# A change to a kernel

A Trainium2 kernel in raw Bass. Each change is traced through the code before it is run; then its result is given, and at the end why.

## The inputs

From the reference program:

~~~python
kernel_name = 'mk_gps_d2_gnn_r16_015d8a'
~~~

The reference program's inputs, by name, type and shape:

~~~text
x: float32 [6250, 256]
src: int32 [100000]
dst: int32 [100000]
edge_weight: float32 [100000]
L0_gnn_W1: float32 [256, 512]
L0_gnn_b1: float32 [512]
L0_gnn_W2: float32 [512, 256]
L0_gnn_b2: float32 [256]
L0_mix_Wq: float32 [256, 256]
L0_mix_Wk: float32 [256, 256]
L0_mix_Wv: float32 [256, 256]
L0_mix_Wm: float32 [256, 256]
L0_mix_W1: float32 [512, 512]
L0_mix_W2: float32 [512, 256]
L0_mix_g1: float32 [256]
L0_mix_b1: float32 [256]
L0_mix_g2: float32 [256]
L0_mix_b2: float32 [256]
L0_ffn_router_w: float32 [32, 256]
L0_ffn_router_b: float32 [32]
L0_ffn_W1: float32 [32, 256, 64]
L0_ffn_b1: float32 [32, 64]
L0_ffn_W2: float32 [32, 64, 256]
L0_ffn_b2: float32 [32, 256]
L1_gnn_weight: float32 [256, 256]
L1_mix_Wq: float32 [4, 256, 256]
L1_mix_Wk: float32 [4, 256, 256]
L1_mix_Wv: float32 [4, 256, 256]
L1_mix_Wo: float32 [4, 256, 256]
L1_mix_bo: float32 [4, 256]
L1_mix_ln1_g: float32 [4, 256]
L1_mix_ln1_b: float32 [4, 256]
L1_mix_W1: float32 [4, 256, 1024]
L1_mix_b1: float32 [4, 1024]
L1_mix_W2: float32 [4, 1024, 256]
L1_mix_b2: float32 [4, 256]
L1_mix_ln2_g: float32 [4, 256]
L1_mix_ln2_b: float32 [4, 256]
L1_ffn_router_w1: float32 [256, 128]
L1_ffn_router_b1: float32 [128]
L1_ffn_router_w2: float32 [128, 6]
L1_ffn_router_b2: float32 [6]
L1_ffn_expert_w1: float32 [6, 256, 256]
L1_ffn_expert_b1: float32 [6, 256]
L1_ffn_expert_w2: float32 [6, 256, 256]
L1_ffn_expert_b2: float32 [6, 256]
L1_ffn_expert_w3: float32 [6, 256, 256]
L1_ffn_expert_b3: float32 [6, 256]
~~~

## The kernel

This version passes the check below. Parts that the changes do not touch are left out, as marked.

~~~python
from contextlib import ExitStack
import concourse.bass as bass
from concourse import mybir
from concourse.alu_op_type import AluOpType as ALU
F32 = mybir.dt.float32
BF16 = mybir.dt.bfloat16
I32 = mybir.dt.int32
U32 = mybir.dt.uint32
ACT = mybir.ActivationFunctionType
AX = mybir.AxisListType
N, D, E = 6250, 256, 100000
T = 125
NT = N // T
CH = 2 * T
NC = N // CH
NP = (NC + 1) // 2
P = 128
EM = E // P
EC = EM + 1
LAST = E - P * EM
STRIP = 14
# ... lines 22 to 24 left out
NG = (E + NT * (GR - 1)) // GR
NS = 2 * NG
# ... lines 27 to 34 left out
ROUND = 12582912.0
GUESS = 0x5F3759DF
MASKED = 1e30
SECOND = 1024.0
PADDING = 1 << 24
HIGH = (SECOND / 2 - 0.5, 1.0 / SECOND)
# ... lines 41 to 98 left out
class Steps:
    def __init__(self, sem, names, total=NC, base=0):
        self.sem, self.count, self.made = sem, {}, base
# ... lines 102 to 135 left out
class Stages:
    def __init__(self, sem, engine):
        self.sem, self.base, self.names, self.ahead = sem, {}, {}, {}
        self.phase, self.next, self.begun = None, 0, 0
        at = 0
# ... lines 141 to 147 left out
    def done(self, phase, stage, i, s=1):
        names, early = self.names[phase], self.ahead[phase]
        if stage in early:
            if first(i):
                return self.sem, self.base[phase] + 2 * early.index(stage) + s + 1
            i = i - 1
        at = self.base[phase] + 2 * len(early) + 2 * names.index(stage) + s + 1
        return self.sem, i * (2 * len(names)) + at
    def add(self, phase, stage, slots, s=None):
# ... lines 157 to 165 left out
        if stage not in early and len(slots) == 1:
# ... lines 167 to 171 left out
        if stage not in early and len(slots) == 1 and set(names[self.next // 2:]) <= set(early):
# ... lines 173 to 176 left out
    def all(self, phase):
        return self.sem, self.base[phase]
class Transfers:
    def __init__(self, sems, phases):
        self.sems, self.phases = sems, phases
    def done(self, phase, i, s):
        before = self.phases.index(phase) * (NP - s)
        return self.sems[s], 16 * i + 16 * (before + 1)
# ... lines 185 to 217 left out
def first(i):
    return isinstance(i, int) and i == 0
def build(nc, a, out):
    ctx = ExitStack()
    with ctx:
        def sb(name, shape, dt=F32):
            return ctx.enter_context(nc.sbuf_tensor("sb_" + name, shape, dt))
# ... lines 225 to 231 left out
        xT_d, qT_d = (dram(n, [NC, 128, 2 * CH]) for n in ("xT", "qT"))
        sorted_d = [dram(f"sorted{e}", [128 * NS, 2]) for e in range(2)]
# ... lines 234 to 236 left out
        free_all = sb("FREE", [128, NT * (D + 1)])
        SUM = [x[0:T, :].rearrange("p (t n) -> p t n", n=D + 1) for x in (state_all, free_all)]
# ... lines 239 to 245 stand in the diff
        rows = sb("rows", [128, RING, D + 1])
        onehot = work["TM"][:, :, :].rearrange("p s n -> p (s n)")[:, 0:RING * T].rearrange("p (u n) -> p u n", n=T)
        srec = sb("srec", [128, NS, 2])
        row_of = sb("row_of", [128, NS])
        gblk = sb("gblk", [1, 2, NG], I32)
        order = sb("order", [1, NT], I32)
# ... lines 252 to 257 left out
        iota_b = sb("iota_b", [P, NT])
# ... lines 259 to 282 left out
        col_at, at = {}, 0
# ... lines 284 to 308 left out
        PSUMS = bank[6:8]
# ... lines 310 to 323 left out
        KSB, rowC = W1[0:T, 3584:3840], W1[0:T, 3840:4096]
        KD, CN, CNT = (HT[:, 0, 2 * n:2 * n + 2, 0:128] for n in range(3))
        select = W1[0:NEXP, 0:1024].bitcast(BF16)
        OHT = W1[0:NEXP, 1024:1024 + 2 * CH].rearrange("p (s n) -> p s n", s=2)
        OHM = W1[0:NEXP, 1536:1536 + CH].bitcast(BF16).rearrange("p (s n) -> p s n", s=2)
        bexp0 = W1[0:NEXP, 2048:2048 + D]
        flat = [HT[:, s, :, :].rearrange("p b n -> p (b n)") for s in range(2)]
        ZA = [x.rearrange("p (s t n) -> p s t n", s=2, t=2) for x in
              (VT[:, :, :, :, :].rearrange("p s t k n -> p (s t k n)"), flat[1][0:T, 0:4 * (D + 2)])]
# ... lines 333 to 337 left out
        w1_exp = [W1[:, 0:512 * NEXP1].rearrange("p (e k n) -> p e k n", e=NEXP1, k=2)] + [
            free_all[:, 512 * NEXP1 * m:512 * NEXP1 * (m + 1)].rearrange("p (e k n) -> p e k n", e=NEXP1, k=2)
            for m in range(2)]
        bexp1 = W1[0:NEXP1, 512 * NEXP1:512 * NEXP1 + D]
        w1_rh, w1_router = part(W0, 512, 2, 128), part(W0, 768, 1, NEXP1)
        spare, taken = srec[:, :, :].rearrange("p t c -> p (t c)"), [0]
        def carve(n, of=128):
            taken[0] += n
            assert taken[0] <= 2 * NS
# ... lines 347 to 365 left out
        exp_of, in_of = (carve(NX, 1).bitcast(I32) for _ in range(2))
# ... lines 367 to 376 left out
        GW, GX = (free_all[0:T, 1024 * 9 + 8 * NT * n:1024 * 9 + 8 * NT * (n + 1)].rearrange("p (t e) -> p t e", t=NT)
# ... lines 378 to 380 left out
        def xs(n, w=1):
            return free_all[:, n * EC:(n + w) * EC]
        src_i, dst_i, ew = xs(0).bitcast(I32), xs(1).bitcast(I32), xs(2)
        pos = [xs(3).bitcast(U32), free_all[:, 8192:8192 + EC].bitcast(U32)]
        rec = [xs(4, 2), free_all[:, 8192 + EC:8192 + 3 * EC]]
        assert 7 * EC <= 8192
# ... lines 387 to 392 stand in the diff
        def strip(n, w=STRIP + 1):
            at = 8 * EC + 3 * NG + 7 * NT + 128 + NT * (STRIP + 1) * n
# ... lines 395 to 452 left out
        sort_step = sem("sort_step")
# ... lines 454 to 457 left out
        def all_scattered(e):
            return [(scattered[e][h], 16 * ((EC - h + FLYING - 1) // FLYING)) for h in range(FLYING)]
# ... lines 460 to 471 left out
        def hold(engine):
            engine.nop(nofuse=True)
        def enter(engine, phase):
# ... lines 475 to 484 left out
            if phase == "A1.0":
                for steps_done in (c0_pe, c0_act, c0_dve):
                    wait(engine, steps_done.end())
                for sems in (x2_stored, xn1_stored):
                    for j in (NC - 2, NC - 1):
                        wait(engine, moved(sems, j))
        def enter_c1(engine):
# ... lines 492 to 498 left out
            engine.wait_ge(row_free, RING + 2 * NS)
# ... lines 500 to 509 left out
                                "cleared"]}
# ... lines 511 to 523 stand in the diff
        FIRST_FIELDS = FIRST_COUNTED + 4
        FIRST_GROUPED = FIRST_FIELDS + 9
        FIRST_BASED = FIRST_GROUPED + 2
# ... lines 527 to 538 stand in the diff
            if c == (FIRST_COLUMNS, 0)[e]:
                return PLACED_AT[e]
# ... lines 541 to 543 left out
        def _(sp):
# ... lines 545 to 554 left out
            for dst, source in edges:
                sp.dma_start(dst[0:LAST, EM:EC], source[P * EM:E].rearrange("(p c) -> p c", c=1))\
# ... lines 557 to 569 left out
            def load_a0(i, slots):
                for s in slots:
                    if not first(i):
                        wait(sp, dve_done.done("A0", "z", i - 1, s))
                    sp.dma_start(XC[s], tiles(a["x"])[:, bass.ds(4 * i + 2 * s, 2), :])\
                        .then_inc(x_loaded.sems[s], 16)
            def store_a0(i, slots):
                for s in slots:
                    wait(sp, dve_done.done("A0", "z", i, s))
                    sp.dma_start(tiles(xn0_d)[:, bass.ds(4 * i + 2 * s, 2), :], ZT[s])\
                        .then_inc(z_stored.sems[s], 16)
                for s in slots:
                    wait(sp, act_done.done("A0", "zT", i, s))
                    sp.dma_start(xT_d[bass.ds(2 * i + s, 1), :, :].rearrange("u p (k n) -> p (u k) n", k=2), FT[s])\
                        .then_inc(f_stored.sems[s], 16)
                for s in slots:
                    wait(sp, dve_done.done("A0", "q", i, s))
                    sp.dma_start(tiles(q0_d)[:, bass.ds(4 * i + 2 * s, 2), :], QT[s])\
# ... lines 588 to 594 left out
            def load_b0(i, slots):
                for s in slots:
                    if not first(i):
                        wait(sp, pe_done.done("B0", "qT", i - 1, s))
                    sp.dma_start(QT[s], tiles(q0_d)[:, bass.ds(4 * i + 2 * s, 2), :])\
# ... lines 600 to 628 left out
            sp.wait_ge(sort_step, PLACED_AT[0] + BLOCKS[0])
# ... lines 630 to 639 left out
            def store_c0(j, into, source, sems):
                for t, b in enumerate(blocks_of(j)):
                    sp.dma_start(tiles(into)[:, bass.ds(b, 1), :], source[j % 2][:, t:t + 1, :]).then_inc(sems[j % 2], 16)
# ... lines 643 to 645 left out
            for j in range(-1, NC + 1):
# ... lines 647 to 657 left out
                if j == NC - 1:
                    wait(sp, c0_pe.done("g", NC - 1))
                    load_l1(0)
            for n in range(LAYERS):
# ... lines 662 to 677 left out
                def load_b1(i, slots, phase=f"B1.{n}"):
# ... lines 679 to 683 left out
                    if phase == f"B1.{LAYERS - 1}":
                        for s in slots:
                            if not first(i):
                                wait(sp, dve_done.done(phase, "xa", i - 1, s))
                            sp.dma_start(XC[s], tiles(x2_d)[:, bass.ds(4 * i + 2 * s, 2), :]).then_inc(x2_read.sems[s], 16)
# ... lines 689 to 714 left out
            def load_tile(t):
                at = sp.value_load(in_of[0:1, t:t + 1], min_val=0, max_val=NEXP1 * CAP_TILES - 1)
                sp.dma_start(XB[t % XRING].rearrange("p u n -> p (u n)").rearrange("p (t n) -> p t n", t=1),
                             by_tile(zs_d)[:, bass.ds(at, 1), :]).then_inc(tile_loaded[t % XRING], 16)
# ... lines 719 to 734 left out
            sp.wait_ge(out_stored, 16 * NC)
        @block.gpsimd
        def _(pool):
# ... lines 738 to 772 left out
            def scatter(e, c):
                if columns_placed(e, c):
                    pool.wait_ge(sort_step, columns_placed(e, c))
# ... lines 776 to 782 left out
            def gather(e, table, t):
                pool.wait_ge(row_free, e * NS + t + 1)
# ... lines 785 to 816 left out
            pool.wait_ge(row_free, RING + NS)
            pool.dma_start(srec[:], sorted_d[1].rearrange("(p t) c -> p t c", p=128)).then_inc(srec_loaded[1], 16)
            wait(pool, c0_pe.end())
            nc.gpsimd.memset(free_all[0:T, :], 0.0).then_inc(sums_zeroed, 1)
# ... lines 821 to 856 left out
        def _(act):
# ... lines 858 to 912 left out
            def body_c0(j):
# ... lines 914 to 921 left out
                def turned(stage, into):
                    if 0 <= c < NC:
                        wait(act, c0_pe.done(stage, c))
                        move(into[c % 2], pfeat(PC[0])).then_inc(*c0_act.add(stage, c))
# ... lines 926 to 1019 left out
            def relu_tile(t, stage, into, source, m):
                wait(act, x_pe.done(stage, t))
# ... lines 1022 to 1024 left out
                ins.then_inc(*x_act.add(stage, t))
# ... lines 1026 to 1041 left out
        def _(dve):
            def self_wait(phase, stage, i, s=1):
                wait(dve, dve_done.done(phase, stage, i, s))
# ... lines 1045 to 1052 left out
            def norm(phase, i, slots, source, pre="", ready=None):
# ... lines 1054 to 1063 left out
                for s in slots:
                    self_wait(phase, pre + "stats", i, s)
                    for t in range(2):
                        if t == 0:
                            hold(dve)
# ... lines 1069 to 1077 left out
            def normed(s, dst, x, t):
                return nc.vector.tensor_scalar(dst[:, t, :], x[:, t, :], MV[:, s, t, 0:1], RY[:, s, t:t + 1],
                                               ALU.subtract, ALU.mult)
            def state(i, s):
                return XM[:, bass.ds(4 * i + 2 * s, 2), :]
            for x, pad in ((src_i, PADDING), (dst_i, PADDING), (ew, 0.0)):
                nc.vector.memset(x[:, EM:EC], pad).then_inc(edges_padded, 1)
# ... lines 1085 to 1093 left out
            def steps(count):
                count = [count]
                def step(ins):
                    ins.then_inc(sort_step, 1)
                    count[0] += 1
                    dve.wait_ge(sort_step, count[0])
                return step
# ... lines 1101 to 1103 left out
            def blocks_of_keys(step, key):
                step(nc.vector.tensor_copy(keyf, key))
                step(nc.vector.tensor_scalar(blk, keyf, float((T - 1) / 2), 1.0 / T, ALU.subtract, ALU.mult))
                step(nc.vector.tensor_scalar(blk, blk, ROUND, ROUND, ALU.add, ALU.subtract))
            def halves_of_blocks(step):
                step(nc.vector.tensor_scalar(half, blk, 0.5, 0.5, ALU.subtract, ALU.mult))
                step(nc.vector.tensor_scalar(half, half, ROUND, ROUND, ALU.add, ALU.subtract))
                step(nc.vector.scalar_tensor_tensor(odd, half, -2.0, blk, ALU.mult, ALU.add))
# ... lines 1112 to 1126 stand in the diff
                blocks_of_keys(step, src_i)
                nc.vector.scalar_tensor_tensor(f0, blk, float(-T), keyf, ALU.mult, ALU.add).then_inc(lanes_made, 1)
                dve.wait_ge(lanes_made, 1)
                halves_of_blocks(step)
                for k in range(NT // 2):
                    dve.wait_ge(sort_step, FIRST_READY - NT // 2 + max(k - 1, 0))
                    nc.vector.scalar_tensor_tensor((is_b, scan)[k % 2], half, iota_b[:, k:k + 1], step_of,
                                                   ALU.is_equal, ALU.mult, accum_out=packed[:, k:k + 1])\
                        .then_inc(sort_step, 1)
                dve.wait_ge(sort_step, FIRST_READY)
                step = steps(FIRST_READY)
                decode_counts(step)
                step(nc.vector.tensor_copy(scan, dst_i))
                step(nc.vector.scalar_tensor_tensor(f0, scan, 128.0, f0, ALU.mult, ALU.add))
                step(nc.vector.tensor_copy(f1, ew))
                step(nc.vector.memset(tmp, 0.0))
            def decode_counts(step):
                pairs_of = tot.rearrange("p (k u) -> p k u", u=2)
                first_of, second_of = (pairs_of[:, :, u:u + 1].rearrange("p k u -> p (k u)") for u in range(2))
                both_of = packed[:, 0:NT // 2]
# ... lines 1147 to 1159 stand in the diff
                own = strip_is[:, :, 1:STRIP + 1]
                lanes = iota_b[:].rearrange("p (b u) -> p b u", u=1).to_broadcast([P, NT, STRIP])
                for n in range(STRIPS):
                    columns = slice(STRIP * n, STRIP * (n + 1))
                    if n:
                        step(nc.vector.tensor_copy(strip_is[:, :, 0], strip_sums[:, :, STRIP]))
                    else:
                        step(nc.vector.tensor_scalar(strip_is[:, :, 0], base, -1.0, None, ALU.add))
                    step(nc.vector.tensor_tensor(own, blk[:, columns].rearrange("p (u c) -> p u c", u=1)
                                                 .to_broadcast([P, NT, STRIP]), lanes, ALU.is_equal))
                    step(nc.vector.tensor_tensor_scan(strip_sums.rearrange("p b c -> p (b c)"),
                                                      strip_keep.rearrange("p b c -> p (b c)"),
# ... lines 1172 to 1178 stand in the diff
                masks.append(strip_is.rearrange("p b c -> p (b c)")[:, 0:EC - FIRST_COLUMNS])
                counts = [x[:, columns] for x in (scan, lane)]
                done = {}
                def after(*marks):
                    dve.wait_ge(sort_step, max([FIRST_REST] + [done[x] for x in marks if x in done]))
                def mark(ins, *of):
                    ins.then_inc(sort_step, 1)
                    done[of] = FIRST_REST + len(done) + 1
                for b in range(NT + 2):
                    if b < NT:
                        after(("copy", b - 4))
                        mark(nc.vector.tensor_scalar(masks[b % 4], blk[:, columns], iota_b[:, b:b + 1], None, ALU.is_equal),
                             "is", b)
                    if 0 <= b - 1 < NT:
                        after(("is", b - 1), ("copy", b - 3))
                        mark(nc.vector.tensor_tensor_scan(counts[(b - 1) % 2], masks[(b - 1) % 4], tmp[:, columns],
                                                          strip_sums[:, b - 1, STRIP:STRIP + 1], ALU.add, ALU.add),
                             "scan", b - 1)
                    if 0 <= b - 2:
                        after(("scan", b - 2), ("copy", b - 3))
# ... lines 1199 to 1226 stand in the diff
                step(nc.vector.memset(start, 0.0))
                step(nc.vector.tensor_scalar(gr, TOT, *to_groups, ALU.mult, ALU.add))
                step(nc.vector.tensor_scalar(gr, gr, ROUND, ROUND, ALU.add, ALU.subtract))
                step(nc.vector.tensor_scalar(grT[:], TOTT, *to_groups, ALU.mult, ALU.add))
                step(nc.vector.tensor_scalar(grT[:], grT[:], ROUND, ROUND, ALU.add, ALU.subtract))
                step(nc.vector.scalar_tensor_tensor(key_row, gr, 64.0, iota_b[:], ALU.mult, ALU.add))
                step(nc.vector.scalar_tensor_tensor(keyT[:], grT[:], 64.0, iota_p[0:NT, :], ALU.mult, ALU.add))
                step(nc.vector.tensor_scalar(is_lower[0:NT, :], key_row[0:NT, :], keyT[:], None, ALU.is_gt))
                step(nc.vector.tensor_copy(gr_wide, grT[:].to_broadcast([NT, 128])))
# ... lines 1236 to 1261 stand in the diff
                step(nc.vector.tensor_tensor(endT[:], baseT[:], grT[:], ALU.add))
                step(nc.vector.tensor_tensor(endT[:], endT[:], lastT[:], ALU.add))
                step(nc.vector.tensor_scalar(begun, iota_g, baseT[:], None, ALU.is_ge))
                step(nc.vector.scalar_tensor_tensor(within, iota_g, endT[:], begun, ALU.is_ge, ALU.subtract))
                if e == 0:
                    step(nc.vector.tensor_scalar(placed_at[0:NT, :], iota_b[0:NT, :], rankT[:], None, ALU.is_equal))
                dve.wait_ge(sort_sums, 3 * e + 3)
# ... lines 1269 to 1280 stand in the diff
            sort_first_strips()
# ... lines 1282 to 1293 left out
                    normed(s, ZT[s], XC[s], 1).then_inc(*dve_done.add("A0", "z", slots, s))
# ... lines 1295 to 1301 stand in the diff
                        .then_inc(*dve_done.add("A0", "kmin", slots, s))
# ... lines 1303 to 1313 left out
                for s in slots:
# ... lines 1315 to 1317 left out
                    elif not first(i):
# ... lines 1319 to 1325 stand in the diff
                if phase == "A0":
# ... lines 1327 to 1329 left out
                    for k in range(2):
                        ins = nc.vector.scalar_tensor_tensor(CN[:, k, :], CTX[:, k, 0:128], float(N), blocks[:],
# ... lines 1332 to 1343 left out
                nc.vector.memset(RUN[:], LOWEST)
# ... lines 1345 to 1351 stand in the diff
            nc.vector.tensor_tensor(rowB[:], rowB[:], rowC, ALU.add).then_inc(degree_step, 1)
# ... lines 1353 to 1375 left out
            def body_b0(i, slots, after):
                norm("B0", i, slots, lambda s: ptok(PB[s]), ready=lambda s: wait(dve, pe_done.done("B0", "msg", i, s)))
                for s in slots:
                    normed(s, TM[s], ptok(PB[s]), 0)
# ... lines 1380 to 1386 stand in the diff
                    if not first(i):
# ... lines 1388 to 1390 left out
                for s in slots:
# ... lines 1392 to 1398 stand in the diff
                    normed(s, TM[s], ptok(PA[s]), 0)
# ... lines 1400 to 1404 left out
                for s in slots:
                    self_wait("B0", "og", i, s)
# ... lines 1407 to 1415 stand in the diff
            def one_hots(turn):
                dve.wait_ge(row_free, turn * RING + (NS + RING))
                lanes = srec[:, bass.ds(turn * RING, RING), 0:1].to_broadcast([128, RING, T])
                nc.vector.tensor_tensor(onehot, iota_t[:].rearrange("p (u n) -> p u n", u=1).to_broadcast([128, RING, T]),
                                        lanes, ALU.is_equal).then_inc(onehot_made, RING)
            def add_groups(e, turn, g0, g1):
                for g in range(g0, g1):
                    b = dve.value_load(gblk[0:1, e, bass.ds(turn * GROUPS + g, 1)], min_val=0, max_val=NT - 1)
                    dve.wait_ge(row_free, turn * RING + (e * NS + RING + 2 * g + 2))
                    dve.wait_ge(group_added, turn * GROUPS + (e * NG + 2 + g))
                    sums = SUM[e][:, bass.ds(b, 1), :]
# ... lines 1427 to 1438 left out
            def add_sums(phase, i, slots):
                for s in slots:
# ... lines 1441 to 1443 left out
                    nc.vector.tensor_tensor(KT[s], ZT[s], SUM[1][:, bass.ds(4 * i + 2 * s, 2), 0:D], ALU.add)\
                        .then_inc(*dve_done.add(phase, "h", slots, s))
            def take_records(e):
                dve.wait_ge(srec_loaded[e], 16)
                count = [4 * e]
                def step(ins):
                    ins.then_inc(srec_taken, 1)
                    count[0] += 1
                    dve.wait_ge(srec_taken, count[0])
                word = srec[:, :, 0:1].rearrange("p t u -> p (t u)")
                step(nc.vector.tensor_scalar(row_of[:], word, 62.0, 1.0 / 128, ALU.subtract, ALU.mult))
                step(nc.vector.tensor_scalar(row_of[:], row_of[:], ROUND, ROUND, ALU.add, ALU.subtract))
                step(nc.vector.scalar_tensor_tensor(word, row_of[:], -128.0, word, ALU.mult, ALU.add))
                step(nc.vector.tensor_copy(row_of[:].bitcast(U32), row_of[:]))
            def make_one_hots(g):
                for u in range(2 * g, 2 * g + 2):
                    if u < NS:
                        dve.wait_ge(row_free, u + 1)
                        nc.vector.tensor_scalar(onehot[:, u % RING, :], iota_t[:], srec[:, u, 0:1], srec[:, u, 1:2],
                                                ALU.is_equal, ALU.mult).then_inc(onehot_made, 1)
            def add_group(g):
# ... lines 1465 to 1467 left out
                sums = SUM[0][:, bass.ds(b, 1), :]
                nc.vector.tensor_tensor(sums, sums, PSUMS[g % 2][0:T, 0:D + 1].rearrange("p (u n) -> p u n", u=1),
                                        ALU.add).then_inc(group_added, 1)
            def of_block(b):
                return XM[:, bass.ds(b, 1), :].rearrange("p u n -> p (u n)")
            def norm_c0(pre, j, sources):
# ... lines 1474 to 1478 left out
                hold(dve)
# ... lines 1480 to 1490 left out
            def normed_c0(s, t, dst, x):
                return nc.vector.tensor_scalar(dst, x, MV[:, s, t, 0:1], RY[:, s, t:t + 1], ALU.subtract, ALU.mult)
            def body_c0(j):
                c, q = j + 1, j - 1
                chain, ends = 0 <= c < NC, 0 <= q < NC
# ... lines 1496 to 1501 left out
                            make_one_hots(g + LEAD)
# ... lines 1503 to 1508 stand in the diff
                    wait(dve, moved(xn0_loaded, c))
# ... lines 1510 to 1515 left out
                if ends:
                    was = blocks_of(q)
                    wait(dve, c0_pe.done("out", q))
                    if chain:
                        wait(dve, c0_pe.done("hT", c))
                    elif q >= 2:
# ... lines 1522 to 1526 left out
                    wait(dve, c0_dve.done("x2", q))
# ... lines 1528 to 1533 stand in the diff
                        wait(dve, moved(xn1_stored, q - 2))
# ... lines 1535 to 1539 left out
                    hold(dve)
                    norm_c0("p", q, [ZT[s][:, t, :] for t in range(2)])
                    for t in range(2):
# ... lines 1543 to 1549 stand in the diff
                    for t in range(2):
                        ins = nc.vector.tensor_tensor(of_block(at[t]), XC[s][:, t, :], ptok(PC[1])[:, t, :], ALU.add)
                    ins.then_inc(*c0_dve.add("x1", c))
                    wait(dve, c0_dve.done("x1", c))
# ... lines 1554 to 1566 stand in the diff
                                            PC[1][0:T, 0:2 * NEXP].rearrange("p (t e) -> p t e", t=2),
                                            rowR[:].rearrange("p (u e) -> p u e", u=1).to_broadcast([T, 2, NEXP]),
                                            ALU.add).then_inc(*c0_dve.add("logit", c))
                    wait(dve, c0_dve.done("logit", c))
                    hold(dve)
# ... lines 1572 to 1575 left out
                    hold(dve)
# ... lines 1577 to 1582 left out
                    for t in range(2):
                        ins = nc.vector.tensor_scalar(OH[:, s, t, :], iota32[:], IXF[:, s, t, 0:1], None, ALU.is_equal)
                    ins.then_inc(*c0_dve.add("one", c))
                units(7)
                if chain:
# ... lines 1588 to 1592 left out
            take_records(0)
            for g in range(LEAD):
# ... lines 1595 to 1600 stand in the diff
                    def after(stage, i=j):
                        wait(dve, a1_dve[n].done(stage, i))
# ... lines 1603 to 1607 left out
                    if slots:
# ... lines 1609 to 1620 left out
                        nc.vector.tensor_tensor(AL[:], RUN[:], NM[:], ALU.subtract)\
                            .then_inc(*a1_dve[n].add("drop", j))
                    for s in slots_of(j + 1):
                        if j >= 1:
                            wait(dve, a1_pe[n].done("ctx", j - 1))
                        for t in range(2):
                            b = 4 * (j + 1) + 2 * s + t
                            ins = nc.vector.tensor_scalar(ZA[(j + 1) % 2][:, s, t, 0:D], XM[:, b, :], MVA[:, b, 0:1],
                                                          DY[:, b:b + 1], ALU.subtract, ALU.mult)
# ... lines 1630 to 1637 left out
                    for s in slots:
# ... lines 1639 to 1641 left out
                        nc.vector.tensor_tensor(heads(QT[s]), heads(ptok(PA[s])), per_head(s), ALU.subtract)\
# ... lines 1643 to 1685 left out
                def begin_b1(i, slots, phase=f"B1.{n}"):
# ... lines 1687 to 1694 left out
                    norm(phase, i, slots, lambda s: state(i, s),
                         ready=lambda s: (self_wait(phase, "bo", i, s), hold(dve)))
# ... lines 1697 to 1777 left out
            def body_c1(j):
                def made(stage, ins, n=j):
                    ins.then_inc(*c1_dve.add(stage, n))
                    wait(dve, c1_dve.done(stage, n))
# ... lines 1782 to 1837 left out
                if j >= 0:
# ... lines 1839 to 1842 left out
                    wait(dve, c1_pe.done("rank", j))
                    made("at", nc.vector.tensor_tensor(
                        AT[:, 0:n], PSUMS[1][0:T, 0:8 * n].rearrange("p (t e) -> p t e", t=n),
                        CAPS.rearrange("p (u e) -> p u e", u=1).to_broadcast([T, n, 8]), ALU.add))
# ... lines 1847 to 1849 left out
                    made("pos", nc.vector.tensor_reduce(POSF[:, at:at + n], PROD[:, 0:n], AX.X, ALU.add))
                    made("index", nc.vector.tensor_copy(POS[:, at:at + n], POSF[:, at:at + n]))
                    made("add", nc.vector.tensor_reduce(ADD, PAIR[:, 0:n].rearrange("p t e -> p e t"), AX.X, ALU.add))
# ... lines 1853 to 1856 left out
            def step(name, ins):
                ins.then_inc(route_step, 1)
                counts[0] += 1
                assert ROUTE_STEPS[counts[0] - 1] == name
                dve.wait_ge(route_step, counts[0])
# ... lines 1862 to 1885 left out
            def place_results():
                placed_so_far = [0]
                def place(ins):
                    ins.then_inc(y_placed, 1)
                    placed_so_far[0] += 1
                    dve.wait_ge(y_placed, placed_so_far[0])
# ... lines 1892 to 1906 left out
            def take_weights(t, m):
                if t >= 2:
                    wait(dve, x_pe.done("ab"[m], t - 2))
                nc.vector.tensor_copy(WX[m][t % 2].rearrange("p k (u n) -> p u k n", u=1),
                                      w1_exp[m][:, bass.ds(of_tile[t], 1), :, :]).then_inc(*x_dve.add(f"w{m}", t))
            def place_gates():
                def wide8(x):
                    return x.rearrange("p (t u) -> p t u", u=1).to_broadcast([T, NT, 8])
                def place(n, ins):
                    ins.then_inc(gates_placed, 1)
                    dve.wait_ge(gates_placed, n)
# ... lines 1918 to 1923 left out
            for b in range(-2, NX + 1):
# ... lines 1925 to 1927 left out
                if t < NX:
# ... lines 1929 to 1932 left out
                    nc.vector.tensor_copy(BIAS[:, t % XRING], biases[:, :, bass.ds(e, 1), :])\
# ... lines 1934 to 1943 left out
            for j in range(NC):
# ... lines 1945 to 1957 left out
        def _(pe):
# ... lines 1959 to 1980 left out
            def sort_counts(e):
                pe.wait_ge(sort_step, COUNTED_AT[e])
# ... lines 1983 to 1986 left out
                pe.wait_ge(sort_step, GROUPED_AT[e])
                nc.tensor.matmul(PSUMS[1][:, 0:NT], gr_wide, is_lower[0:NT, :], start=True, stop=True)
                nc.tensor.matmul(PSUMS[1][0:NT, 64:65], is_lower[0:NT, :], grT[:], start=True, stop=True)
# ... lines 1990 to 1996 stand in the diff
                                           start=True, stop=True)
                ins.then_inc(sort_sums, 1)
            def sum_groups(e, turn, g0, g1):
                for u in range(2 * g0, 2 * g1):
                    pe.wait_ge(gathered[u], turn * 16 + (16 * (e * NS // RING + 1)))
                    pe.wait_ge(onehot_made, turn * RING + (e * NS + u + 1))
# ... lines 2003 to 2054 left out
            def add_context(dst, s):
                for k in range(2):
                    for t in range(2):
                        ins = nc.tensor.matmul(dst[:, 256 * k:256 * k + 129], KT[s][:, t, 128 * k:128 * k + 128],
                                               VT[:, s, t, k, :], start=(t == 0), stop=(t == 1))
# ... lines 2060 to 2125 left out
            def body_c0(j):
                c = j + 1
                ffn, chain = 0 <= j < NC, 0 <= c < NC
# ... lines 2129 to 2248 left out
            for n in range(LAYERS):
# ... lines 2250 to 2299 left out
                def body_b1(i, slots, after, phase=f"B1.{n}", begin_next=begin_b1):
# ... lines 2301 to 2313 left out
                    def down(p, stage):
                        for s in slots:
# ... lines 2316 to 2318 left out
                            tokens(ptok(PA[s]), HT[:, s], w1_down, 2 * p, 2 * p + 2, p == 0, p == 3)\
                                .then_inc(*pe_done.add(phase, stage, slots, s))
# ... lines 2321 to 2342 left out
            def body_c1(j):
# ... lines 2344 to 2360 left out
                if j >= 0:
                    n = 2 * len_of(j)
                    wait(pe, c1_dve.done("pair", j))
                    rank = PSUMS[1][0:T, 0:8 * n].rearrange("p (t e) -> p t e", t=n)
# ... lines 2365 to 2368 left out
                    nc.tensor.matmul(rank, ones[0:T, 0:T], ACC.rearrange("p (u e) -> p u e", u=1).to_broadcast([T, n, 8]),
                                     start=False, stop=True, skip_group_check=True).then_inc(*c1_pe.add("rank", j))
# ... lines 2371 to 2490 left out
~~~

## The check

Each version is built for the chip and then run in the instruction-level simulator with its race detector on. The run must end, and the outputs must be finite and agree with the reference within bounds. A version can fail by a data race, a semaphore race, a deadlock, NaN or inf, wrong values, a read of memory that it has not written, or a refusal by the build. The simulator fills memory that was never written with NaN and refuses most reads of bytes that still belong to an earlier tile.

## Change 1, to the kernel above

~~~diff
--- before.py
+++ after.py
@@ -239,7 +239,8 @@
         XM = SUM[0][:, :, 0:D]
         MVA = sb("MVA", [T, NT, 2])
         work = {n: sb("work_" + n, [128, 2, 512]) for n in ("XC", "ZT", "QT", "KT", "TM", "FT", "QF")}
-        VT = sb("VT", [T, 2, 2, 2, 129])
+        VT_all = sb("VT", [128, 2, 2, 2, 129])
+        VT = VT_all[0:T, :, :, :, :]
         HT = sb("HT", [128, 2, 8, CH])
         W0 = sb("W0", [128, 2048])
         W1 = sb("W1", [128, 4096])
@@ -387,6 +388,11 @@
         keyf, blk, is_b, scan, rank, start, lane, tmp = (state_all[:, n * EC:(n + 1) * EC] for n in range(8))
         half, odd, step_of = keyf, lane, start
         iota_g, begun, within = (state_all[0:NT, n:n + NG] for n in range(8 * EC, 8 * EC + 3 * NG, NG))
+        blk_kept, at_kept = W1[:, 2304:2304 + EC], W1[:, 2304 + EC:2304 + 2 * EC]
+        kept = free_all[:, 8192 + 3 * EC:8192 + 5 * EC].rearrange("p (n c) -> p n c", n=2)
+        is_kept = [kept[:, n, :] for n in range(2)]
+        counts_kept = [VT_all[:, :, :, :, :].rearrange("p s t k n -> p (s t k n)")[:, 0:EC], free_all[:, 8192:8192 + EC]]
+        base_kept = sb("base_kept", [128, NT])
         tot, gr, key_row, base, packed, is_lower, placed_at = (
             state_all[:, n:n + NT] for n in range(8 * EC + 3 * NG, 8 * EC + 3 * NG + 7 * NT, NT))
         gr_wide = state_all[0:NT, 8 * EC + 3 * NG + 7 * NT:8 * EC + 3 * NG + 7 * NT + 128]
@@ -511,13 +517,6 @@
         def context(phase, step):
             before = sum(len(CONTEXT_STEPS[kind(p)]) for p in CONTEXTS[:CONTEXTS.index(phase)])
             return context_step, before + CONTEXT_STEPS[kind(phase)].index(step) + 1
-        PREPARED = 13
-        RANKED = PREPARED + 2 * NT
-        COUNTED = RANKED + 3
-        DECODED = COUNTED + 6
-        GROUPED = DECODED + 9
-        BASED = GROUPED + 2
-        PLACE = 2 * NT + 6
         BLOCKS = (10, 8)
         FIRST_READY = 7 + NT // 2
         FIRST_COUNTED = FIRST_READY + 3
@@ -527,12 +526,18 @@
         STRIP_STEPS = 5 + 5
         FIRST_REST = FIRST_BASED + STRIP_STEPS * STRIPS
         FIRST_PLACED = FIRST_REST + 3 * NT + 5
-        SORT_BASE = (0, FIRST_PLACED + BLOCKS[0])
-        COUNTED_AT = (FIRST_COUNTED, SORT_BASE[1] + COUNTED)
-        DECODED_AT = (FIRST_FIELDS, SORT_BASE[1] + DECODED)
-        GROUPED_AT = (FIRST_GROUPED, SORT_BASE[1] + GROUPED)
-        PLACED_AT = (FIRST_PLACED, SORT_BASE[1] + BASED + PLACE)
-        SORT_END = PLACED_AT[1] + BLOCKS[1]
+        SECOND_BEGUN = FIRST_PLACED + BLOCKS[0]
+        SECOND_READY = SECOND_BEGUN + 11
+        SECOND_COUNTED = SECOND_READY + NT // 2 + 3
+        SECOND_GROUPED = SECOND_COUNTED + 9
+        SECOND_BASED = SECOND_GROUPED + 3
+        SECOND_KEPT = SECOND_BASED + BLOCKS[1] + 1
+        SECOND_PLACED = SECOND_KEPT + 3 * NT + 5
+        COUNTED_AT = (FIRST_COUNTED, SECOND_COUNTED)
+        DECODED_AT = (FIRST_FIELDS, SECOND_COUNTED)
+        GROUPED_AT = (FIRST_GROUPED, SECOND_GROUPED)
+        BLOCKS_AT = (FIRST_PLACED, SECOND_BASED)
+        PLACED_AT = (FIRST_PLACED, SECOND_PLACED)
         def columns_placed(e, c):
             if e == 0 and c < FIRST_COLUMNS and c % STRIP == 0:
                 return FIRST_BASED + STRIP_STEPS * (c // STRIP + 1)
@@ -1112,15 +1117,44 @@
                 step(nc.vector.tensor_scalar(step_of, odd, SECOND - 1.0, 1.0, ALU.mult, ALU.add))
             def sort_prepare_second():
                 f0, f1 = fields_of(1)
-                step = steps(SORT_BASE[1])
+                step = steps(SECOND_BEGUN)
                 blocks_of_keys(step, dst_i)
                 step(nc.vector.scalar_tensor_tensor(f0, blk, float(-T), keyf, ALU.mult, ALU.add))
                 halves_of_blocks(step)
                 step(nc.vector.tensor_copy(scan, src_i))
                 step(nc.vector.scalar_tensor_tensor(f0, scan, 128.0, f0, ALU.mult, ALU.add))
                 step(nc.vector.memset(f1, 1.0))
-                step(nc.vector.memset(rank, 0.0))
-                step(nc.vector.memset(tmp, 0.0))
+            def sort_second_count(k):
+                dve.wait_ge(sort_step, k + SECOND_READY)
+                nc.vector.scalar_tensor_tensor(is_b, half, iota_b[:, bass.ds(k, 1)], step_of, ALU.is_equal, ALU.mult,
+                                               accum_out=packed[:, bass.ds(k, 1)]).then_inc(sort_step, 1)
+            def sort_second_counted():
+                dve.wait_ge(sort_step, SECOND_COUNTED - 3)
+                decode_counts(steps(SECOND_COUNTED - 3))
+            def sort_second_keep():
+                dve.wait_ge(sort_step, SECOND_KEPT - 1)
+                nc.vector.tensor_copy(blk_kept, blk).then_inc(sort_step, 1)
+            def sort_second_place(c, n):
+                j, stage = n % 2, n // 2
+                b = 2 * c + j
+                before = SECOND_KEPT + 6 * c + n
+                dve.wait_ge(sort_step, before - (0 if n == 5 else 1 if c or n else 0))
+                if stage == 0:
+                    ins = nc.vector.tensor_scalar(is_kept[j], blk_kept, iota_b[:, b:b + 1], None, ALU.is_equal)
+                elif stage == 1:
+                    ins = nc.vector.tensor_tensor_scan(counts_kept[j], is_kept[j], is_kept[j], base_kept[:, b:b + 1],
+                                                       ALU.add, ALU.max)
+                else:
+                    ins = nc.vector.copy_predicated(at_kept, is_kept[j].bitcast(I32), counts_kept[j])
+                ins.then_inc(sort_step, 1)
+            def sort_second_slots():
+                dve.wait_ge(sort_step, SECOND_PLACED - 5)
+                step, at, slot = steps(SECOND_PLACED - 5), at_kept, is_kept[0]
+                step(nc.vector.tensor_scalar(slot, at, 63.5, 1.0 / 128, ALU.subtract, ALU.mult))
+                step(nc.vector.tensor_scalar(slot, slot, ROUND, ROUND, ALU.add, ALU.subtract))
+                step(nc.vector.scalar_tensor_tensor(at, slot, -128.0, at, ALU.mult, ALU.add))
+                step(nc.vector.scalar_tensor_tensor(at, at, float(NS), slot, ALU.mult, ALU.add))
+                step(nc.vector.tensor_copy(pos[1], at))
             def sort_first_counts():
                 f0, f1 = fields_of(0)
                 step = steps(0)
@@ -1147,13 +1181,13 @@
                 step(nc.vector.tensor_scalar(second_of, both_of, *HIGH, ALU.subtract, ALU.mult))
                 step(nc.vector.tensor_scalar(second_of, second_of, ROUND, ROUND, ALU.add, ALU.subtract))
                 step(nc.vector.scalar_tensor_tensor(first_of, second_of, -SECOND, both_of, ALU.mult, ALU.add))
-            def slots_placed(step, e, columns):
+            def slots_placed(step, columns):
                 at, slot = (x[:, columns] for x in (start, lane))
                 step(nc.vector.tensor_scalar(slot, at, 63.5, 1.0 / 128, ALU.subtract, ALU.mult))
                 step(nc.vector.tensor_scalar(slot, slot, ROUND, ROUND, ALU.add, ALU.subtract))
                 step(nc.vector.scalar_tensor_tensor(at, slot, -128.0, at, ALU.mult, ALU.add))
                 step(nc.vector.scalar_tensor_tensor(at, at, float(NS), slot, ALU.mult, ALU.add))
-                step(nc.vector.tensor_copy(pos[e][:, columns], at))
+                step(nc.vector.tensor_copy(pos[0][:, columns], at))
             def sort_first_strips():
                 dve.wait_ge(strip_kept, 2)
                 step = steps(FIRST_BASED)
@@ -1172,7 +1206,7 @@
                                                       strip_is.rearrange("p b c -> p (b c)"), 0.0, ALU.mult, ALU.add))
                     step(nc.vector.tensor_tensor(strip_own, own, strip_sums[:, :, 1:STRIP + 1], ALU.mult))
                     step(nc.vector.tensor_reduce(start[:, columns], strip_own.rearrange("p b c -> p c b"), AX.X, ALU.add))
-                    slots_placed(step, 0, columns)
+                    slots_placed(step, columns)
             def sort_first_rest():
                 columns = slice(FIRST_COLUMNS, EC)
                 masks = [x[:, columns] for x in (is_b, rank, keyf)]
@@ -1199,28 +1233,7 @@
                         mark(nc.vector.copy_predicated(start[:, columns], masks[(b - 2) % 4].bitcast(I32),
                                                        counts[(b - 2) % 2]), "copy", b - 2)
                 dve.wait_ge(sort_step, FIRST_PLACED - 5)
-                slots_placed(steps(FIRST_PLACED - 5), 0, columns)
-            def sort_rank(e, k):
-                before = SORT_BASE[e] + PREPARED
-                dve.wait_ge(sort_step, k * 4 + before)
-                nc.vector.scalar_tensor_tensor(is_b, half, iota_b[:, bass.ds(k, 1)], step_of, ALU.is_equal, ALU.mult)\
-                    .then_inc(sort_step, 1)
-                dve.wait_ge(sort_step, k * 4 + (before + 1))
-                nc.vector.tensor_tensor_scan(scan, is_b, tmp, 0.0, ALU.add, ALU.add).then_inc(sort_step, 1)
-                dve.wait_ge(sort_step, k * 4 + (before + 2))
-                nc.vector.tensor_copy(packed[:, bass.ds(k, 1)], scan[:, EC - 1:EC]).then_inc(sort_step, 1)
-                hold(dve)
-                nc.vector.copy_predicated(rank, is_b.bitcast(I32), scan).then_inc(sort_step, 1)
-            def sort_decode(e):
-                dve.wait_ge(sort_step, SORT_BASE[e] + RANKED)
-                step = steps(SORT_BASE[e] + RANKED)
-                decode_counts(step)
-                step(nc.vector.tensor_scalar(is_b, rank, *HIGH, ALU.subtract, ALU.mult))
-                step(nc.vector.tensor_scalar(is_b, is_b, ROUND, ROUND, ALU.add, ALU.subtract))
-                step(nc.vector.scalar_tensor_tensor(rank, is_b, -SECOND, rank, ALU.mult, ALU.add))
-                step(nc.vector.tensor_tensor(is_b, is_b, rank, ALU.subtract))
-                step(nc.vector.tensor_tensor(is_b, is_b, odd, ALU.mult))
-                step(nc.vector.tensor_tensor(rank, rank, is_b, ALU.add))
+                slots_placed(steps(FIRST_PLACED - 5), columns)
             def sort_groups(e):
                 dve.wait_ge(sort_sums, 3 * e + 1)
                 step = steps(DECODED_AT[e])
@@ -1236,26 +1249,10 @@
                 dve.wait_ge(sort_sums, 3 * e + 2)
                 step(nc.vector.tensor_copy(base, BASE))
                 step(nc.vector.scalar_tensor_tensor(base, base, float(GR), BEFORE, ALU.mult, ALU.add))
-            is_b2 = lane
-            def sort_start(k):
-                before = SORT_BASE[1] + BASED
-                for j, buffer in enumerate((is_b, is_b2)):
-                    dve.wait_ge(sort_step, k * 4 + (before + j - 1))
-                    nc.vector.tensor_scalar(buffer, blk, iota_b[:, bass.ds(2 * k + j, 1)],
-                                            base[:, bass.ds(2 * k + j, 1)], ALU.is_equal, ALU.mult)\
-                        .then_inc(sort_step, 1)
-                for j, buffer in enumerate((is_b, is_b2)):
-                    dve.wait_ge(sort_step, k * 4 + (before + 2 * j + 1))
-                    nc.vector.tensor_tensor(start, start, buffer, ALU.add)\
-                        .then_inc(sort_step, 1)
-            def sort_place_second():
-                begun = SORT_BASE[1] + BASED + 2 * NT
-                dve.wait_ge(sort_step, begun)
-                step = steps(begun)
-                step(nc.vector.scalar_tensor_tensor(start, start, -1.0, rank, ALU.add, ALU.add))
-                slots_placed(step, 1, slice(0, EC))
+                if e == 1:
+                    step(nc.vector.tensor_scalar(base_kept[:], base, -1.0, None, ALU.add))
             def sort_blocks(e):
-                step = steps(PLACED_AT[e])
+                step = steps(BLOCKS_AT[e])
                 step(nc.vector.tensor_copy(baseT[:], BASET))
                 step(nc.vector.tensor_copy(rankT[:], RANKT))
                 step(nc.vector.tensor_scalar(lastT[:], rankT[:], float(NT - 1), float(NG), ALU.is_equal, ALU.mult))
@@ -1269,12 +1266,9 @@
                 step(nc.vector.tensor_scalar(gblk[:, e, :], TILE_OF, -1.0, None, ALU.mult))
                 if e == 0:
                     step(nc.vector.tensor_copy(order[:], ORDER))
-            def rank_beside(i, h):
+            def count_beside(i, h):
                 if not (isinstance(i, int) and 4 * i + 2 * h >= NT):
-                    sort_rank(1, i * 2 + h)
-            def start_beside(i, h):
-                if not (isinstance(i, int) and 4 * i + 2 * h >= NT):
-                    sort_start(i * 2 + h)
+                    sort_second_count(i * 2 + h)
             dve.wait_ge(consts_made, 8)
             sort_first_counts()
             sort_groups(0)
@@ -1295,7 +1289,7 @@
             def body_a0(i, slots, after):
                 if after:
                     begin_a0(i + 1, after)
-                rank_beside(i, 0)
+                count_beside(i, 0)
                 for s in slots:
                     wait(dve, pe_done.done("A0", "k", i, s))
                     nc.vector.tensor_scalar(KT[s], ptok(PB[s]), 0.0, None, ALU.min)\
@@ -1319,7 +1313,7 @@
                         self_wait("A0", "ctx", i - 1, 1)
                     nc.vector.tensor_tensor(CTX[:], CTX[:], PB[s][:, :].rearrange("p (k n) -> p k n", k=2)[:, :, 0:129],
                                             ALU.add).then_inc(*dve_done.add("A0", "ctx", slots, s))
-                rank_beside(i, 1)
+                count_beside(i, 1)
             pairs_next(dve, begin_a0, body_a0)
             self_wait("A0", "ctx", NP - 1)
             def make_context(phase):
@@ -1345,7 +1339,7 @@
                 nc.vector.memset(CTX[:], 0.0).then_inc(context_step, 1)
                 wait(dve, context(phase, "cleared"))
             make_context("A0")
-            sort_decode(1)
+            sort_second_counted()
             sort_groups(1)
             enter(dve, "B0")
             dve.wait_ge(weights_loaded["B0"], weight_loads["B0"])
@@ -1380,7 +1374,6 @@
                     normed(s, TM[s], ptok(PB[s]), 1).then_inc(*dve_done.add("B0", "m", slots, s))
                 if after:
                     begin_b0(i + 1, after)
-                start_beside(i, 0)
                 for s in slots:
                     wait(dve, z_loaded.done("B0", i, s))
                     wait(dve, x_loaded.done("B0", i, s))
@@ -1392,7 +1385,6 @@
                     self_wait("B0", "ox", i, s)
                     nc.vector.tensor_tensor(KT[s], KT[s], both(rowB[:]), ALU.add)\
                         .then_inc(*dve_done.add("B0", "or", slots, s))
-                start_beside(i, 1)
                 norm("B0", i, slots, lambda s: ptok(PA[s]), "o",
                      ready=lambda s: wait(dve, pe_done.done("B0", "out", i, s)))
                 for s in slots:
@@ -1407,9 +1399,9 @@
                     nc.vector.tensor_tensor(KT[s], KT[s], TM[s], ALU.add)\
                         .then_inc(*dve_done.add("B0", "r", slots, s))
             pairs_next(dve, begin_b0, body_b0)
-            sort_place_second()
             sort_blocks(1)
-            dve.wait_ge(sort_step, SORT_END)
+            sort_second_keep()
+            dve.wait_ge(sort_step, SECOND_KEPT)
             nc.vector.memset(zero[:], 0.0)
             nc.vector.memset(state_all[0:T, :], 0.0).then_inc(agg_zeroed, 1)
             dve.wait_ge(agg_zeroed, 1)
@@ -1503,6 +1495,9 @@
                 def blocks_of(step):
                     return [dve.value_load(order[0:1, 2 * step + t:2 * step + t + 1], min_val=0, max_val=NT - 1)
                             for t in range(2)]
+                def place(n):
+                    if chain:
+                        sort_second_place(c, n)
                 if chain:
                     at = blocks_of(c)
                     dve.wait_ge(group_added, 2 + min(NG, UNITS * (c + 1)))
@@ -1528,6 +1523,7 @@
                     hold(dve)
                     norm_c0("n", q, [KT[s][:, t, :] for t in range(2)])
                 units(1)
+                place(0)
                 if ends:
                     scale_c0("n", q)
                     if not chain and q >= 2:
@@ -1543,7 +1539,9 @@
                         ins = nc.vector.tensor_copy(MVA[:, bass.ds(was[t], 1), :], MV[:, s, t:t + 1, :])
                     ins.then_inc(*c0_dve.add("ptake", q))
                 units(2)
+                place(1)
                 units(3)
+                place(2)
                 if chain:
                     wait(dve, c0_pe.done("g", c))
                     wait(dve, moved(r_loaded, c))
@@ -1554,13 +1552,16 @@
                     hold(dve)
                     norm_c0("", c, [of_block(b) for b in at])
                 units(4)
+                place(3)
                 if chain:
                     scale_c0("", c)
                     for t in range(2):
                         ins = normed_c0(s, t, QT[s][:, t, :], of_block(at[t]))
                     ins.then_inc(*c0_dve.add("z", c))
                 units(5)
+                place(4)
                 units(6)
+                place(5)
                 if chain:
                     wait(dve, c0_pe.done("logit", c))
                     nc.vector.tensor_tensor(LG[:, s, :, :],
@@ -1595,6 +1596,8 @@
                 make_one_hots(g)
             for j in range(-2, NC + 1):
                 body_c0(j)
+                if j == NC - 2:
+                    sort_second_slots()
             enter(dve, "A1.0")
             for n in range(LAYERS):
                 def body_a1(j, n=n):
@@ -1990,7 +1993,7 @@
                 nc.tensor.matmul(PSUMS[1][0:NT, 65:66], is_lower[0:NT, :], ones[0:NT, 0:1], start=True, stop=True)\
                     .then_inc(sort_sums, 1)
             def sort_tiles(e):
-                pe.wait_ge(sort_step, PLACED_AT[e] + 8 - e)
+                pe.wait_ge(sort_step, BLOCKS_AT[e] + 8 - e)
                 ins = nc.tensor.matmul(PSUMS[1][0:1, 0:NG], iota_p[0:NT, :], within, start=True, stop=True)
                 if e == 0:
                     ins = nc.tensor.matmul(PSUMS[1][0:1, NG:NG + NT], iota_p[0:NT, :], placed_at[0:NT, :],
~~~

### Trace

1. The diff, in order.
 - VT becomes a 125-partition view of VT_all [128, 2, 2, 2, 129].
 - New views: blk_kept W1[2304:3086], at_kept W1[3086:3868], is_kept in free_all above rec[1], and counts_kept in VT_all and free_all[8192:8974]. base_kept [128, 50] is newly allocated.
 - The sort_step constants for the second sort are rewritten, and BLOCKS_AT is added.
 - rank and tmp memsets leave sort_prepare_second. Five functions are added for counting, keeping, placing and slots.
 - slots_placed loses its argument e. sort_rank, sort_decode, sort_start and sort_place_second go. sort_groups(1) gains a step for base_kept.
 - A0 counts beside its body, B0 no longer does start work, and C0 runs six place steps per chain trip. The slots follow body_c0(NC - 2).
 - PE sort_tiles waits on BLOCKS_AT.

2. Constants: does every base match its number of increments? NT = 50, NC = 25, EC = 782. Preparation has 3 + 1 + 4 + 3 = 11 steps, which matches SECOND_READY. Counting adds 25 and decode_counts 3, giving SECOND_COUNTED. sort_groups(1) has nine steps from the start memset to gr_wide, which gives SECOND_GROUPED. Two base steps and base_kept make 3. sort_blocks(1) has seven steps before the PE sum and gblk after it, eight in all, and sort_tiles waits for BLOCKS_AT[1] + 7. The copy into blk_kept waits for SECOND_BASED + 8 = SECOND_KEPT - 1 and makes SECOND_KEPT. Placement adds 25 × 6 = 150 = 3 × NT, and the slots add 5. All bases agree.

3. Counting: `dve.wait_ge(sort_step, k + SECOND_READY)`. The first trip has k = 0, a middle one i = 6, h = 1 has k = 13, and the last has i = 12, h = 0, k = 24; i = 12, h = 1 is refused by 4 * 12 + 2 >= 50. Each wait covers the previous write of is_b. packed[:, 0:25] is filled, which is what decode_counts reads. This closes.

4. Dependencies in C0, where a missing DVE wait would allow a stale read according to the Trainium skill's VectorE page. For c = 0, let K = SECOND_KEPT. n = 0 waits K, after blk_kept is made. n = 1 waits K. Scan 0 at n = 2 waits K + 1, so mask 0 is complete. Scan 1 waits K + 2, so mask 1 is complete. Copy 0 at n = 4 waits K + 3, after scan 0. Copy 1 waits K + 5, after scan 1 and after copy 0 on at_kept. At c = 1, mask 0 waits K + 5, so copy 0 has read it; mask 1 waits K + 6, so copy 1 has finished. At c = 24, n = 5 waits K + 149. sort_second_slots waits K + 150. No internal race.

5. Memory bounds and lifetimes. free_all is 50 × 257 = 12850 columns; is_kept ends at 8192 + 5 × 782 = 12102. VT_all has 1032 columns against 782. at_kept ends at 3868 and overlaps rowC from 3840, but rowC's printed DVE use is the rowB addition before B0. bexp0 ends at 2304, where blk_kept begins. counts_kept[1] shares bytes with pos[1], which is written only by the last slot step, after all copies. Pool clears free_all only behind `wait(pool, c0_pe.end())`; its waits for scatters lie in omitted lines.

6. Is at_kept defined everywhere? Real keys match one of 50 blocks. Padding in column 781, partitions 32 to 127, matches none and keeps older W1 contents. The first sort gives those entries start = 0, which would name record 0. Whether the scatter excludes those rows is in omitted lines. Their old bytes alone decide nothing here.

7. Can the later placement deadlock with Pool? columns_placed(1, 0) now demands SECOND_PLACED, reached after body_c0(23). That body needs `dve.wait_ge(group_added, 2 + min(NG, UNITS * (c + 1)))` at c = 24, hence the first gathers. If Pool issues scatter(1, 0) ahead of those gathers, there is a cycle. The Pool order is omitted, so this remains open.

8. Scan arithmetic. The unchanged strip code uses op0 = mult with the keep tensor and op1 = add with the indicators, so the recurrence is state = (data0 op0 state) op1 data1. The new call is:
`tensor_tensor_scan(counts_kept[j], is_kept[j], is_kept[j], base_kept[:, b:b + 1], ALU.add, ALU.max)`.
It gives state = max(is + state, is), started from base - 1. With base = 20, the start is 19, a zero leaves 19 and a match gives 20, as required. Max is then inert.

9. What if base = 0? Then the start is -1. A leading non-match gives max(-1, 0) = 0, and the first match gives 1. If the first element matches, max(0, 1) = 1. The required position is 0. The removed code made base * is - 1 + rank, with rank 1 on the first match, which gives base itself.

10. Does base = 0 occur? BASE sums gr over blocks with a lower key, so the lowest-key block has sum zero. base = GR * BASE + BEFORE; the matmul making BEFORE is omitted, but old positions equal base + rank - 1 and the slot formula maps 0 through 127 to slot 0. Dense zero-based positions therefore require BEFORE = 0 on partition 0. That block's partition 0 takes positions 1 through m rather than 0 through m - 1.

11. Follow the collision. The next partition has base m. For m > 0 its start m - 1 is nonnegative, so its first match correctly takes m. Partition 0's last record also takes m. Both write one sorted record, so one destination edge is lost, and position 0 receives no edge. The record is used as a gather index and lane, so the affected node's SUM[1] loses a neighbour. The output bound and the initial fill are omitted, so the visibility of this one-edge fault is uncertain.

12. Forecast: step counts and waits close, and the local buffers are ordered. The hidden Pool order leaves a possible hang, but the printed scan gives a definite off-by-one wherever base is zero. This ranks first as finite wrong values, with doubt about whether one lost edge exceeds the tolerance.

Verdict before the run: it gives wrong values (chance of passing: 37 in 100).

### Result

The version read memory that it had not written, or went out of bounds.

~~~text
RuntimeError: Attempt to read data for sbuf tensor sb_W1 (id: 19) accessed memory that's partially uninitialized
~~~

## Trying a fix

Step 6 names the fault: `at_kept` in `sb_W1` gets only masked writes, so column 781 of partitions 32 to 127 keeps likely unwritten bytes, which `sort_second_slots` reads. A counted fill of `at_kept` must precede the first `copy_predicated`. Step 9's off-by-one is mended too: the scan starts from base, and the slots subtract one.

~~~diff
--- before.py
+++ after.py
@@ -532,5 +532,5 @@
         SECOND_GROUPED = SECOND_COUNTED + 9
         SECOND_BASED = SECOND_GROUPED + 3
-        SECOND_KEPT = SECOND_BASED + BLOCKS[1] + 1
+        SECOND_KEPT = SECOND_BASED + BLOCKS[1] + 2
         SECOND_PLACED = SECOND_KEPT + 3 * NT + 5
         COUNTED_AT = (FIRST_COUNTED, SECOND_COUNTED)
@@ -1133,6 +1133,7 @@
                 decode_counts(steps(SECOND_COUNTED - 3))
             def sort_second_keep():
-                dve.wait_ge(sort_step, SECOND_KEPT - 1)
+                dve.wait_ge(sort_step, SECOND_KEPT - 2)
                 nc.vector.tensor_copy(blk_kept, blk).then_inc(sort_step, 1)
+                nc.vector.memset(at_kept, 1.0).then_inc(sort_step, 1)
             def sort_second_place(c, n):
                 j, stage = n % 2, n // 2
@@ -1151,9 +1152,9 @@
                 dve.wait_ge(sort_step, SECOND_PLACED - 5)
                 step, at, slot = steps(SECOND_PLACED - 5), at_kept, is_kept[0]
-                step(nc.vector.tensor_scalar(slot, at, 63.5, 1.0 / 128, ALU.subtract, ALU.mult))
+                step(nc.vector.tensor_scalar(slot, at, 64.5, 1.0 / 128, ALU.subtract, ALU.mult))
                 step(nc.vector.tensor_scalar(slot, slot, ROUND, ROUND, ALU.add, ALU.subtract))
                 step(nc.vector.scalar_tensor_tensor(at, slot, -128.0, at, ALU.mult, ALU.add))
                 step(nc.vector.scalar_tensor_tensor(at, at, float(NS), slot, ALU.mult, ALU.add))
-                step(nc.vector.tensor_copy(pos[1], at))
+                step(nc.vector.tensor_scalar(pos[1], at, float(-NS), None, ALU.add))
             def sort_first_counts():
                 f0, f1 = fields_of(0)
@@ -1251,5 +1252,5 @@
                 step(nc.vector.scalar_tensor_tensor(base, base, float(GR), BEFORE, ALU.mult, ALU.add))
                 if e == 1:
-                    step(nc.vector.tensor_scalar(base_kept[:], base, -1.0, None, ALU.add))
+                    step(nc.vector.tensor_copy(base_kept[:], base))
             def sort_blocks(e):
                 step = steps(BLOCKS_AT[e])
~~~

The memset defines all of `at_kept`, and the wait for SECOND_KEPT covers it and the block copy. Its extra increment moves every later base by one. With starts of at least 0 the max is inert; a count one too high becomes NS too high after the slot arithmetic and is removed, so padding gets position 0. Left-out uses of W1 or VT in C0 and the order of the Pool scatters could still bring a race or a deadlock. Chance of passing: 66 in 100.

The patched version passed the check.

The run confirms that with the fill, the changed counts and the unshifted start together the check passes; no hunk ran alone, and the patched version was not run on a chip. The patch cures the fault for one more counted write and keeps the placement in C0. The cause's "partitions 32 to 127" is too wide: the `rowB` addition reads `rowC`, so column 3867 was written on partitions 0 to 124. "Likely" there guesses at left-out lines. The message names `sb_W1` but not the reading instruction, so that the slot steps made the read is inferred from the printed code.

## Why change 1 failed

The deciding rule comes from the stated check: bytes that were never written may as a rule not be read by a VectorE arithmetic instruction such as `tensor_scalar`, whatever becomes of the value. The removed placement accumulated in `start`, which `memset(start, 0.0)` had filled. Harm to a chip from this read is unclear: stale bytes would become positions for the padding entries, and whether those are scattered is not printed. If they are not, the fill by itself only quiets the check, and the changed counts are what mends the values.

The trace in hindsight. Step 6 found the place and dropped it with "Their old bytes alone decide nothing here". It assumed that older contents existed. A search for a full write of `at_kept` ahead of the slot steps would have found none, only the predicated copy. Step 12's "the local buffers are ordered" spoke of order and left initialisation out.

Steps 8 to 11 rest on sound scan arithmetic: a start of -1 under `ALU.add, ALU.max` counts one too high from the first element on, match or not, where the base is zero. The failing run stopped before it could show this, so the forecast of finite wrong values in step 12 missed the result, and whether those values exceed the bound remains untested. The patched version does not have that fault: it keeps `base_kept` unshifted and removes the surplus in the last slot step. The possible Pool hang in step 7 did not stop the patched version, whose slot steps still follow `body_c0(NC - 2)`.

To carry over. When a predicated copy's result moves to a new buffer, find the full write that precedes it under the new name, and check the elements that no predicate selects, such as padding.
